# A change to a kernel

A Trainium2 kernel in raw Bass. Each change is traced through the code before it is run; then its result is given, and at the end why.

## The inputs

From the reference program:

~~~python
kernel_name = 'mk_recurrent_d1_jaxref_r8_1110f9'
~~~

The reference program's inputs, by name, type and shape:

~~~text
L0_attn_hidden_states: float32 [4, 512, 256]
L0_attn_qkv_w: float32 [3072, 256]
L0_attn_g_w: float32 [2048, 256]
L0_attn_b_w: float32 [16, 256]
L0_attn_gk_w: float32 [16, 256]
L0_attn_conv_w: float32 [3072, 4]
L0_attn_out_norm_w: float32 [128]
L0_attn_o_w: float32 [256, 2048]
L0_ffn_w1: float32 [704, 256]
L0_ffn_w2: float32 [704, 256]
L0_ffn_w3: float32 [256, 704]
~~~

## The kernel

This version passes the check below. Parts that the changes do not touch are left out, as marked.

~~~python
from contextlib import ExitStack
import concourse.bass as bass
from concourse import mybir
F32 = mybir.dt.float32
BF16 = mybir.dt.bfloat16
I32 = mybir.dt.int32
ALU = mybir.AluOpType
ACT = mybir.ActivationFunctionType
AX = mybir.AxisListType
P = 128
NB = 4
HG = 4
NC = 4
SEQ = NC * P
NG = 4
NI = NB * NG
D = 256
KD = D // P
F = 704
FM = 6
# ... lines 21 to 26 stand in the diff
C_CAU, C_IND, C_THREE = 834, 962, 1474
C_END = C_THREE + P
class Count:
    def __init__(self, sem, per, step=1, start=0):
        self.sem, self.per, self.step, self.start = sem, per, step, start
    def after(self, n, k):
        return (n * self.per + k) * self.step + self.start
def wait(eng, count, n, k):
# ... lines 35 to 59 stand in the diff
        for s in CORE:
            if s[0] == "L":
                yield s, c, 0
            elif s[0] == "R":
                yield (s, c - 1, 0) if c else (s, NC - 1, -1)
# ... lines 65 to 71 stand in the diff
        for name, j, shift in STEPS:
            n = k + shift
            if name in stages and not (isinstance(n, int) and not 0 <= n < NI):
                stages[name](n, (parity + shift) % 2, j)
    body(-1, 1)
    body(0, 0)
    with eng.Fori(0, (NI - 2) // 2) as i:
        body(2 * i + 1, 1)
        body(2 * i + 2, 0)
    body(NI - 1, 1)
    body(NI, 0)
RSQRT_STEPS = 3 + 3 * NEWTON
def rsqrt_steps(dve, sem, done, x, h, y, t):
    dve.wait_ge(sem, done)
    dve.tensor_scalar(h, x, -0.5, None, ALU.mult).then_inc(sem, 1)
    dve.tensor_scalar(y.bitcast(I32), x.bitcast(I32), 1, None, ALU.arith_shift_right).then_inc(sem, 1)
    dve.wait_ge(sem, done + 2)
    dve.tensor_scalar(y.bitcast(I32), y.bitcast(I32), -1.0, RSQRT_SEED, ALU.mult, ALU.add).then_inc(sem, 1)
    for i in range(NEWTON):
        dve.wait_ge(sem, done + 3 + 3 * i)
        dve.tensor_tensor(t, y, y, ALU.mult).then_inc(sem, 1)
        dve.wait_ge(sem, done + 4 + 3 * i)
        dve.tensor_tensor(t, t, h, ALU.mult).then_inc(sem, 1)
        dve.wait_ge(sem, done + 5 + 3 * i)
        dve.scalar_tensor_tensor(y, t, 1.5, y, ALU.add, ALU.mult).then_inc(sem, 1)
def attention_kernel(nc, x, wa, cw, bgk, wo, onw, w1t, w2t, w3t, cst, rows, diag, tri_d, out):
    ctx = ExitStack()
    with ctx:
        def sb(name, shape, dt=F32):
            return ctx.enter_context(nc.sbuf_tensor(name, shape, dt))
        def two(name, cols, dt=F32):
            return [sb(f"{name}{j}", [P, cols], dt) for j in range(2)]
        xnT = sb("xnT", [P, KD, NB * SEQ])
        acc = sb("acc", [P, NB * NC * D])
        cs = sb("cs", [P, C_ALL])
# ... lines 107 to 110 left out
        GX = sb("GX", [P, NC, HG * P], BF16)
        eG, eGC, wK = sb("eG", [P, NI * 16]), sb("eGC", [P, NI * 16]), sb("wK", [P, NI * 16])
# ... lines 113 to 137 stand in the diff
            return ctx.enter_context(nc.semaphore(name))
        def heads(t, c=None):
            a = t[:, :] if c is None else t[:, c * SEQ:(c + 1) * SEQ]
            return a.rearrange("p (h t) -> p h t", h=HG)
        def halves(t, c, odd, w):
            a = t[:, c * SEQ:(c + 1) * SEQ] if not isinstance(t, bass.AP) else t
            return a.rearrange("p (g a u) -> p g a u", a=2, u=w)[:, :, odd, :]
        def each(v, n=P):
            return v.unsqueeze(2).to_broadcast([P, v.shape[1], n])
        ident = cs[:, C_ID:C_ID + P]
# ... lines 148 to 156 left out
        with nc.Block() as block:
# ... lines 158 to 175 left out
            @block.gpsimd
            def _(pool):
# ... lines 178 to 187 stand in the diff
                    pool.tensor_copy(cau[:, c * P:(c + 1) * P], c0[:, C_CAU - C_ALL:C_CAU - C_ALL + P]).then_inc(s_init, 1)
                pool.tensor_copy(one3[:, :], c0[:, C_THREE - C_ALL:C_THREE - C_ALL + P]).then_inc(s_init, 1)
# ... lines 190 to 249 left out
            def _(act):
# ... lines 251 to 257 left out
                act.wait_ge(s_cum, 1)
                act.activation(eG[:, :], banks[1][:, 0:256], ACT.Exp).then_inc(s_eg, 1)
# ... lines 260 to 265 stand in the diff
                for q in range(8):
                    kk, tq = q // 4, q % 4
# ... lines 268 to 281 left out
                pe.wait_ge(s_g, 10)
                for q, src in enumerate((Gs, Gs, Hs, Hs)):
# ... lines 284 to 296 stand in the diff
        def wait_bank(pe, name, n):
            j, m = RING_AT[name] - BANKS, n
            while True:
                if j < 0:
                    j, m = j + len(RING), m - 1
                    if isinstance(m, int) and m < 0:
                        return
                use = RING[j]
                here = use is not None
# ... lines 306 to 312 stand in the diff
            @block.tensor
            def _(pe):
                def project(n, p, t):
                    name = f"P{t}" if t < 6 else f"G{t - 6}"
                    if t in (0, 2, 6):
# ... lines 318 to 338 stand in the diff
                        wait(pe, C[ready], n, k)
                        wait_bank(pe, name, n)
                        t = src[p] if isinstance(src, list) else src
                        for c in range(NC):
                            mm = pe.transpose(bank(name)[:, c * P:(c + 1) * P], t[:, c * P:(c + 1) * P], ident)
                        mm.then_inc(C[done].sem, 1)
# ... lines 345 to 353 stand in the diff
                    wait(pe, C["sq"], n, 2 + c)
                    if c == 0:
# ... lines 356 to 359 left out
                    mm.then_inc(C["sqp"].sem, 1)
# ... lines 361 to 380 left out
                    mm.then_inc(C["otp"].sem, 1)
# ... lines 382 to 389 left out
                def half(t, c, odd, w):
                    a = halves(t, c or 0, odd, w)
                    n = a.shape[1] // HG
                    return [a[:, h * n:(h + 1) * n, :] for h in range(HG)]
                def pair(b, h, o):
# ... lines 395 to 436 stand in the diff
                    if c == 0:
# ... lines 438 to 440 left out
                    pe.matmul(bO[:, :], KT[p][:, c * P:(c + 1) * P], S[:, :], start=True, stop=True).then_inc(C["ks"].sem, 1)
                def rb(n, p, c):
                    if c:
                        wait(pe, C["rr"], n, c)
                    else:
                        wait(pe, C["vn"], n, 1)
# ... lines 447 to 454 stand in the diff
                    wait(pe, C["pt"], n, c + 1)
                    if c:
                        wait(pe, C["qt"], n, c)
                    else:
                        wait(pe, C["oe"], n, 0)
                    for h in range(HG):
# ... lines 461 to 467 stand in the diff
                        return
                    wait(pe, C["kh"], n, c + 1)
# ... lines 470 to 482 stand in the diff
            def _(act):
                def conv_start(n, p, t):
                    if t == 0:
# ... lines 486 to 493 stand in the diff
                    if t < 2:
                        wait(act, C["gate"], n - 1, HG)
                    act.activation(th[t % 2][:, :], cacc[t % 2][:, :], ACT.Tanh, scale=0.5).then_inc(C["th"].sem, 1)
                def gate_tanh(n, p, h):
                    wait(act, C["proj"], n, 7 + h)
                    if h < 2:
                        wait(act, C["silu"], n, 6)
                    else:
# ... lines 502 to 521 stand in the diff
                    act.activation(PT[p][:, c * SEQ:(c + 1) * SEQ], bank(f"E{c}")[:, :], ACT.Exp).then_inc(C["e"].sem, 1)
# ... lines 523 to 526 left out
                    act.activation(gr[:, :], bank(f"QR{c}")[:, :], ACT.Exp).then_inc(C["eq"].sem, 1)
                def lc(n, p, c):
                    wait(act, C["x32"], n, c + 1)
                    act.mul(halves(X32, 0, 0, 32), bX[:, 0:256].rearrange("p (g u) -> p g u", u=32), -1.0).then_inc(C["xe32"].sem, 1)
                def le(n, p, c):
                    wait(act, C["x64"], n, c + 1)
# ... lines 533 to 549 stand in the diff
                    last.then_inc(C["fs"].sem, 1)
                bodies(act, dict(P=conv_start, H=silu_tanh, G=gate_tanh, GS=gram_scaled, TK=k_rows, TV=v_rows, E=decay,
                                  QR=row_decay, OT=scale_out, Lc=lc, Le=le, Lf=lf, Rb=rb, Rc=rc))
# ... lines 553 to 560 stand in the diff
                        dve.scalar_tensor_tensor(a[:, d:SEQ], b[:, 0:SEQ - d], cwt[:, t, 3 - d:4 - d], a[:, d:SEQ],
                                                 ALU.mult, ALU.add).then_inc(C["conv"].sem, 1)
                def silu(n, p, t):
# ... lines 564 to 576 left out
                    dve.scalar_tensor_tensor(dst, a, 1.0, b, ALU.add, ALU.mult).then_inc(C["silu"].sem, 1)
                def gate(n, p, h):
                    wait(dve, C["th"], n, 7 + h)
                    wait(dve, C["ot"], n - 2, 4)
# ... lines 581 to 615 stand in the diff
                    t = PT[p][:, c * SEQ:(c + 1) * SEQ]
                    dve.scalar_tensor_tensor(t, bank(f"QK{c}")[:, :], rk[p][:, c:c + 1], t,
                                             ALU.mult, ALU.mult).then_inc(C["pt"].sem, 1)
                def la(n, p, c):
                    wait(dve, C["x16"], n, c + 1)
                    neg = cs[:, C_NEG:C_NEG + 64].unsqueeze(1).to_broadcast([P, HG, 64])
                    dve.tensor_tensor(halves(Xf, 0, 0, 16).rearrange("p (h m) u -> p h m u", h=HG),
                                      bX[:, 0:256].rearrange("p (h m u) -> p h m u", h=HG, m=4),
# ... lines 624 to 648 stand in the diff
                    if c < NC - 1:
                        wait(dve, C["su"], n, c + 1)
                        if c == 0:
                            dve.tensor_copy(S[:, :], bS[:, :]).then_inc(C["s"].sem, 1)
                        else:
                            wait(dve, C["s"], n, c)
                            for h in range(HG):
                                j = 4 * c + h
                                s = S[:, h * P:(h + 1) * P]
                                last = dve.scalar_tensor_tensor(s, s, dec[p][:, j:j + 1], bS[:, h * P:(h + 1) * P],
                                                                ALU.mult, ALU.add)
                            last.then_inc(C["s"].sem, 1)
# ... lines 661 to 677 stand in the diff
                    sg = SG[p][:, :].rearrange("p (h t) -> p h t", h=HG)[:, :, c * P:(c + 1) * P]
                    dve.scalar_tensor_tensor(heads(OT[c % 2]), bank(f"OT{c}")[:, :].rearrange("p (h t) -> p h t", h=HG),
                                             wv[:, 0:1], sg, ALU.mult, ALU.mult).then_inc(C["ot"].sem, 1)
                def add_out(n, p, c):
# ... lines 682 to 688 stand in the diff
                def square_k(n, p, t):
                    if t:
# ... lines 691 to 693 left out
                    pool.tensor_tensor(sqr[:, :], KT[p][:, :], KT[p][:, :], ALU.mult).then_inc(C["sq"].sem, 1)
# ... lines 695 to 699 left out
                    pool.tensor_tensor(sqr[:, :], q, q, ALU.mult).then_inc(C["sq"].sem, 1)
# ... lines 701 to 711 left out
                def invert_blocks(n, p, _):
# ... lines 713 to 731 left out
                    for a, src in ((0, blkU[:, :, :].rearrange("p r t -> p t r")), (1, blkU[:, :, :])):
                        for half, mcol in ((0, C_EVEN), (1, C_ODD)):
                            last = pool.tensor_tensor(blkO[:, a, :, 16 * half:16 * half + 16], src,
# ... lines 735 to 751 stand in the diff
                    pool.tensor_tensor(heads(Kh[c % 2]), k, each(wk[p][:, 4 * c:4 * c + 4]), ALU.mult).then_inc(C["kh"].sem, 1)
                def square_o(n, p, c):
                    wait(pool, C["oe"], n, c + 1)
# ... lines 755 to 767 stand in the diff
                def row_parts(n):
                    wait(sp, C["ep"], n - 1, 4)
                    wait(sp, C["qrp"], n - 1, 3)
                    i = n % NI
                    for a in range(3):
                        g = rows[bass.ds(i * 16, 16), a, :].rearrange("(o r) t -> o r t", o=1)
                        sp.dma_start(GX[a:a + 1].rearrange("p c (h t) -> p (c h) t", h=HG), g).then_inc(C["rowl"].sem, 16)
                        h = rows[bass.ds(256 + i * 16, 16), a, :].rearrange("(c h) t -> h c t", h=HG)
                        sp.dma_start(HX[3 + 4 * a:7 + 4 * a], h).then_inc(C["rowl"].sem, 16)
                def out_weights(n):
                    wait(sp, C["outp"], n - 1, 4)
                    sp.dma_start(wot[:], wo[bass.ds(n % NG, 1)].rearrange("a p h d -> (a p) h d")).then_inc(C["wol"].sem, 16)
                def blocks_out(n, p):
                    wait(sp, C["bp"], n, 4)
                    for b in range(8):
                        src = BP[p][16 * b:16 * b + 16, :].rearrange("p (u t) -> p u t", t=P)[:, :, 16 * b:16 * b + 16]
                        dst = diag.rearrange("(u b) r t -> b r u t", b=8)[b]
                        sp.dma_start(dst, src).then_inc(C["dgw"].sem, 16)
# ... lines 786 to 821 stand in the diff
                with sp.Fori(0, (NI - 2) // 2) as i:
                    body(2 * i + 1, 1)
                    out_weights(2 * i + 1)
# ... lines 825 to 838 stand in the diff
        tg = [Kh[j][:, 0:D] for j in range(2)]
        ug = [OT[j][:, 0:D] for j in range(2)]
# ... lines 841 to 890 left out
                def split(b):
                    at = bass.ds(b * SEQ, SEQ)
                    r = xnT[:, :, at]
                    for j in range(3):
                        if j:
                            dve.wait_ge(f_lo, b * 5 + 2 * j)
                        dve.tensor_copy(parts[j][:, :, at], r).then_inc(f_lo, 1)
                        if j < 2:
                            dve.wait_ge(f_lo, b * 5 + 2 * j + 1)
                            dve.tensor_tensor(r, r, parts[j][:, :, at], ALU.subtract).then_inc(f_lo, 1)
# ... lines 901 to 979 left out
def kernel(**inputs):
# ... lines 981 to 992 left out
        "wa": tiles.reshape(NG, NT, P, KD, P).transpose(0, 4, 1, 3, 2),
# ... lines 994 to 1002 left out
    args = {k[3:]: nc.dram_tensor(k, v.shape, mb.dt.from_np(v.dtype), kind="ExternalInput").ap() for k, v in arrays.items()}
    args["rows"] = nc.dram_tensor("rows", (4 * P, 3, P), BF16, kind="Internal").ap()
    args["diag"] = nc.dram_tensor("diag", (P, 16, 16), F32, kind="Internal").ap()
    args["tri_d"] = nc.dram_tensor("tri_d", (P, 2, 16, 32), F32, kind="Internal").ap()
# ... lines 1007 to 1010 left out
~~~

## The check

Each version is built for the chip and then run in the instruction-level simulator with its race detector on. The run must end, and the outputs must be finite and agree with the reference within bounds. A version can fail by a data race, a semaphore race, a deadlock, NaN or inf, wrong values, a read of memory that it has not written, or a refusal by the build. The simulator fills memory that was never written with NaN and refuses most reads of bytes that still belong to an earlier tile.

## Change 1, to the kernel above

~~~diff
--- before.py
+++ after.py
@@ -21,6 +21,7 @@
 FR = F - (FM - 1) * P
 NT = 2 * HG + 2
 RSQRT_SEED = float(0x5F3759DF)
+OUT_EPS = 1e-5
 NEWTON = 3
 C_ID, C_TRI, C_STR, C_ONES, C_EYE, C_NEG, C_EVEN, C_ODD = 0, 128, 256, 384, 512, 768, 832, 833
 C_ALL = 834
@@ -35,25 +36,31 @@
     v = count.after(n, k)
     if not isinstance(v, int) or v > count.start:
         eng.wait_ge(count.sem, v)
-RING = [
-    ("P0", "conv", 3, 0), ("P1", "conv", 6, 0), ("SK", "nk", 1, 0), ("GR", "gh", 1, 0), ("TV", "vn", 1, 0),
-    ("TK", "kn", 1, 0), ("GT", "gr", 1, 0), ("E0", "e", 1, 0), ("E1", "e", 2, 0), ("E2", "e", 3, 0),
-    ("E3", "e", 4, 0), ("P2", "conv", 9, 0), ("P3", "conv", 12, 0), ("OT0", "ot", 1, 1), ("P4", "conv", 15, 0),
-    ("OUT0", "acc", 1, 1), ("P5", "conv", 18, 0), ("OT1", "ot", 2, 1), ("SQ0", "nq", 1, 0), ("OUT1", "acc", 2, 1),
-    ("QK0", "pt", 1, 0), ("QK1", "pt", 2, 0), ("OT2", "ot", 3, 1), ("QK2", "pt", 3, 0), ("OUT2", "acc", 3, 1),
-    ("QK3", "pt", 4, 0), ("OT3", "ot", 4, 1), ("QR1", "eq", 1, 0), ("QR2", "eq", 2, 0), ("OUT3", "acc", 4, 1),
-    ("QR3", "eq", 3, 0), ("G0", "gate", 1, 0), ("G1", "gate", 2, 0), ("G2", "gate", 3, 0), ("G3", "gate", 4, 0),
-    None,
-]
-RING_AT = {u[0]: j for j, u in enumerate(RING) if u}
-BANKS = 3
 CORE = "La . Ra . Lb . Lc . Rb . Ld . Le . Rc . Lf .".split()
 FILL = [
-    ["P0", "P1", "H0", "H1 SK", "GR", "TV", "TK GS", "GT E0", "E1"],
-    ["FN E2", "E3", "P2", "P3 H2", "OT0 H3", "P4", "OUT0 H4", "P5", "OT1 H5"],
-    ["SQ0 SQ1", "OUT1", "SQ2 SQ3", "QK0", "QK1", "OT2 IV", "QK2", "OUT2", "QK3"],
-    ["OT3", "QR1 QR2", "OUT3", "QR3", "G0", "G1", "G2", "G3", ""],
+    ["P0", "P1", "", "C0", "H0 GR", "C1 SK", "H1 P2", "GS TV", "TK GT"],
+    ["FN E0", "E1", "P3", "C2 E2", "H2 E3", "C3 OT0", "H3", "OUT0", "OT1 P4"],
+    ["OUT1", "P5", "IV", "C4", "H4 OT2", "C5", "H5 OUT2", "SQ0 OT3", "SQ1 OUT3 G0"],
+    ["SQ2 QK0", "SQ3", "QK1", "QK2 QR1", "QR2 G1", "QK3 QR3", "G2", "G3", ""],
 ]
+BACK = ("FN", "OT", "OUT")
+FREED = {"P": ("raw", 6), "SK0": ("nk", 1), "GR0": ("gh", 1), "TV0": ("vn", 1), "TK0": ("kn", 1), "GT0": ("gr", 1),
+         "E": ("e", 4), "OT": ("ot", 4), "OUT": ("acc", 4), "SQ0": ("nq", 1), "QK": ("pt", 4), "QR": ("eq", 3),
+         "G": ("gate", 4)}
+BANKS = 3
+def ring():
+    uses = []
+    for stage in " ".join(" ".join(f) for f in FILL).split():
+        name = stage.rstrip("0123456789")
+        j = int(stage[len(name):] or 0)
+        if name in FREED:
+            uses.append((stage, FREED[name][0], j if name == "QR" else j + 1, name in BACK))
+        elif f"{name}{j}" in FREED:
+            uses.append((f"{name}{j}", FREED[f"{name}{j}"][0], 1, False))
+    return uses + [None] * (-len(uses) % BANKS)
+RING = ring()
+RING_AT = {u[0]: j for j, u in enumerate(RING) if u}
+assert not any(u[3] for u in RING[-BANKS:] if u)
 def steps():
     for c in range(NC):
         gaps = iter(FILL[c])
@@ -65,7 +72,7 @@
             else:
                 for f in next(gaps).split():
                     name = f.rstrip("0123456789")
-                    yield name, int(f[len(name):] or 0), -1 if name in ("FN", "OT", "OUT") else 1
+                    yield name, int(f[len(name):] or 0), -1 if name in BACK else 1
 STEPS = list(steps())
 def bodies(eng, stages):
     def body(k, parity):
@@ -113,25 +120,27 @@
         wv = sb("wv", [P, 1])
         KT, Kn, Vn = two("KT", SEQ), two("Kn", SEQ), two("Vn", SEQ)
         QT, SG, BP, PT = two("QT", 4 * SEQ), two("SG", 4 * SEQ), two("BP", 4 * SEQ), two("PT", 4 * SEQ)
-        rk, cq, so = two("rk", NC), two("cq", 16), two("so", 16)
+        rk, eq2, so = two("rk", NC), two("eq2", 16), two("so", 16)
         wk, sR, dec = two("wk", 16), two("sR", 16), two("dec", 16)
-        T16, U16, OB = sb("T16", [P, 4 * SEQ]), sb("U16", [P, 4 * SEQ]), sb("OB", [P, 4 * SEQ])
-        wt = sb("wt", [P, NT, KD, P])
+        T, U = sb("T", [P, 4 * SEQ]), two("U", 4 * SEQ)
+        OB = sb("OB", [P, 4 * SEQ])
+        wt = sb("wt", [P, 6, KD, P])
         wot = sb("wot", [P, HG, D])
         cwt = sb("cwt", [P, 6, 4])
-        cacc, th = two("cacc", SEQ), two("th", SEQ)
+        xr, cacc, th = two("xr", SEQ), two("cacc", SEQ), two("th", SEQ)
         sqr = sb("sqr", [P, SEQ])
         VT = sb("VT", [P, SEQ])
         gr = sb("gr", [P, SEQ])
         gsb = VT
         Xf, X32, X64 = sb("Xf", [P, SEQ]), sb("X32", [P, SEQ]), sb("X64", [P, HG * 64])
-        T32, U32 = sb("T32", [P, SEQ]), two("U32", SEQ)
-        Rb, Yb, S, o2 = sb("Rb", [P, SEQ]), sb("Yb", [P, SEQ]), sb("S", [P, SEQ]), sb("o2", [P, SEQ])
+        RY = sb("RY", [P, SEQ])
+        S, o2 = sb("S", [P, SEQ]), sb("o2", [P, SEQ])
         Kh, OT = two("Kh", SEQ), two("OT", SEQ)
         blkB, blkU, blkt = sb("blkB", [P, 16, 16]), sb("blkU", [P, 16, 16]), sb("blkt", [P, 64])
         blkO = sb("blkO", [P, 2, 16, 32])
         newton = [sb(f"newton{j}", [P, 16]) for j in range(4)]
-        fo = sb("fo", [P, 16])
+        kx, fx, fo = sb("kx", [P, NC]), sb("fx", [P, 16]), sb("fo", [P, 16])
+        nhalf = sb("nhalf", [P, 16])
         banks = [ctx.enter_context(nc.psum_tensor(f"bank{j}", [P, 512], F32)) for j in range(8)]
         bX, bZ, bO, bY, bS = banks[3:8]
         def sem(name):
@@ -178,10 +187,11 @@
                 for t in (Xf, X32, X64, HX, GX):
                     pool.memset(t[:], 0.0).then_inc(s_init, 1)
                 pool.memset(acc[:, :], 0.0).then_inc(s_init, 1)
-                for t in (T16, U16):
+                for t in (T, *U):
                     pool.memset(t[:, :], 0.0).then_inc(s_init, 1)
+                pool.memset(nhalf[:, :], -0.5).then_inc(s_init, 1)
                 pool.wait_ge(s_c, 32)
-                pool.wait_ge(s_init, 8)
+                pool.wait_ge(s_init, 10)
                 for c in range(NC):
                     pool.tensor_copy(GX[:, c, :], c0[:, C_IND - C_ALL:C_IND - C_ALL + 512]).then_inc(s_init, 1)
                     pool.tensor_copy(HX[:, c, :], c0[:, C_THREE - C_ALL:C_THREE - C_ALL + P]).then_inc(s_init, 1)
@@ -260,6 +270,8 @@
                 act.activation(eGC[:, :], banks[1][:, 256:512], ACT.Exp).then_inc(s_eg, 1)
                 act.wait_ge(s_w, 1)
                 act.activation(wK[:, :], Ws, ACT.Exp).then_inc(s_eg, 1)
+                act.wait_ge(s_eg, 1)
+                act.mul(eG[:, :], eG[:, :], -1.0).then_inc(s_eg, 1)
             @block.tensor
             def _(pe):
                 pe.wait_ge(s_c, 32)
@@ -284,13 +296,13 @@
                     mm = pe.transpose(banks[2][:, q * P:(q + 1) * P], src[:, (q % 2) * P:(q % 2 + 1) * P], ident)
                 mm.then_inc(s_rt, 1)
         C = {name: Count(sem(name), per) for name, per in dict(
-            proj=NT, acc_=6, conv=18, th=6 + HG, silu=6, sq=5, stat=1, sqp=4, nk=RSQRT_STEPS + 4, nq=RSQRT_STEPS + 2,
+            proj=NT, raw=6, conv=18, th=6 + HG, silu=6, sq=5, stat=1, sqp=4, nk=1, kn_=1, ks_=3, nq=1,
             tkp=1, kn=1, tvp=1, vn=1, grp=1, gh=1, gtp=1, gr=1, ep=4, e=4, bp=4, qkp=4, pt=4, qrp=3, eq=3, qt=3,
-            gate=4, sub=33, x16=4, xm=4, z16=4, u32=4, cp=4, x32=4, xe32=4, z32=4, u64=4, x64=4, xe64=4, z64=4, uf=4,
-            ks=3, rr=3, y=4, ye=4, o=4, oe=4, su=3, s=3, kh=3, o2=4, sr=4, nf=RSQRT_STEPS + 4, fs=4, otp=4, ot=4,
+            gate=4, sub=33, x16=4, xm=4, z16=4, u32=4, x32=4, xe32=4, z32=4, u64=4, x64=4, xe64=4, z64=4, uf=4,
+            ks=3, rr=3, y=4, ye=4, o=4, oe=4, su=3, s=3, kh=3, o2=4, sr=4, fx=1, nf=1, clr=4, fs=4, otp=4, ot=4,
             outp=4, acc=4).items()}
         C["outp"].start = 1
-        for name, per in dict(wkv=1, wq=1, wg=1, cl=1, wol=1, rowl=6, dgw=8, dgr=1, tuw=2, tur=16).items():
+        for name, per in dict(wkv=1, wq=1, wg=1, cl=1, wol=1, rowl=6, dgw=8, dgr=1, tuw=2, tr=8, ur=8).items():
             C[name] = Count(sem(name + "_dma"), per, 16)
         def bank(name):
             return banks[RING_AT[name] % BANKS]
@@ -306,7 +318,7 @@
                 if here and isinstance(m, int):
                     here = 2 <= m < NI + 2 if use[3] else m < NI
                 if here:
-                    wait(pe, C[use[1]], m - 2 * use[3], use[2])
+                    wait(pe, C[use[1]], m - 2 if use[3] else m, use[2])
                     return
                 j -= BANKS
         with nc.Block() as block:
@@ -318,21 +330,21 @@
                         wait(pe, C[{0: "wkv", 2: "wq", 6: "wg"}[t]], n, 1)
                     wait_bank(pe, name, n)
                     for kk in range(KD):
-                        mm = pe.matmul(bank(name)[:, :], wt[:, t, kk, :], xnT[:, kk, bass.ds((n // NG) * SEQ, SEQ)],
+                        mm = pe.matmul(bank(name)[:, :], wt[:, t if t < 6 else t - 4, kk, :], xnT[:, kk, bass.ds((n // NG) * SEQ, SEQ)],
                                        start=(kk == 0), stop=(kk == KD - 1))
                     mm.then_inc(C["proj"].sem, 1)
                 def gram(n, p, _):
                     wait(pe, C["silu"], n, 1)
-                    wait_bank(pe, "GR", n)
+                    wait_bank(pe, "GR0", n)
                     for c in range(NC):
                         kc = KT[p][:, c * P:(c + 1) * P]
-                        mm = pe.matmul(bank("GR")[:, c * P:(c + 1) * P], kc, kc, start=True, stop=True)
+                        mm = pe.matmul(bank("GR0")[:, c * P:(c + 1) * P], kc, kc, start=True, stop=True)
                     mm.then_inc(C["grp"].sem, 1)
                 def gram_t(n, p, _):
                     wait(pe, C["gh"], n, 1)
-                    wait_bank(pe, "GT", n)
+                    wait_bank(pe, "GT0", n)
                     for c in range(NC):
-                        mm = pe.transpose(bank("GT")[:, c * P:(c + 1) * P], gsb[:, c * P:(c + 1) * P], ident)
+                        mm = pe.transpose(bank("GT0")[:, c * P:(c + 1) * P], gsb[:, c * P:(c + 1) * P], ident)
                     mm.then_inc(C["gtp"].sem, 1)
                 def rows_of(src, ready, k, name, done):
                     def go(n, p, _):
@@ -345,9 +357,9 @@
                     return go
                 def stats_k(n, p, _):
                     wait(pe, C["sq"], n, 1)
-                    wait_bank(pe, "SK", n)
+                    wait_bank(pe, "SK0", n)
                     for c in range(NC):
-                        mm = pe.matmul(bank("SK")[:, c:c + 1], sqr[:, c * P:(c + 1) * P], cs[:, C_ONES:C_ONES + 1],
+                        mm = pe.matmul(bank("SK0")[:, c:c + 1], sqr[:, c * P:(c + 1) * P], cs[:, C_ONES:C_ONES + 1],
                                        start=True, stop=True)
                     mm.then_inc(C["stat"].sem, 1)
                 def stats_q(n, p, c):
@@ -395,42 +407,41 @@
                     return b[:, o + 64 * h:o + 64 * h + 64]
                 def la(n, p, c):
                     if c == 0:
-                        wait(pe, C["tur"], n, 16)
+                        wait(pe, C["ur"], n, 8)
+                        wait(pe, C["tr"], n, 8)
                     wait(pe, C["xe64"], n, c)
                     for h in range(HG):
-                        mm = pe.matmul(pair(bX, h, 0), heads(BP[p], c)[:, h, :], half(T16, c, 0, 16)[h], start=True, stop=True)
+                        mm = pe.matmul(pair(bX, h, 0), heads(BP[p], c)[:, h, :], half(T, c, 0, 16)[h], start=True, stop=True)
                     mm.then_inc(C["x16"].sem, 1)
                 def lb_(n, p, c):
                     wait(pe, C["xm"], n, c + 1)
                     wait(pe, C["uf"], n, c)
                     for h in range(HG):
-                        pe.matmul(pair(bZ, h, 0), heads(U16, c)[:, h, :], half(Xf, None, 0, 16)[h], start=True, stop=True)
-                        mm = pe.matmul(pair(bZ, h, 256), heads(Xf)[:, h, :], half(U16, c, 1, 16)[h], start=True, stop=True)
+                        pe.matmul(pair(bZ, h, 0), heads(U[p], c)[:, h, :], half(Xf, None, 0, 16)[h], start=True, stop=True)
+                        mm = pe.matmul(pair(bZ, h, 256), heads(Xf)[:, h, :], half(U[p], c, 1, 16)[h], start=True, stop=True)
                     mm.then_inc(C["z16"].sem, 1)
                 def lc(n, p, c):
                     wait(pe, C["u32"], n, c + 1)
-                    wait(pe, C["cp"], n, c + 1)
-                    for h in range(HG):
-                        mm = pe.matmul(pair(bX, h, 0), heads(BP[p], c)[:, h, :], half(T32, None, 0, 32)[h], start=True, stop=True)
+                    for h in range(HG):
+                        mm = pe.matmul(pair(bX, h, 0), heads(BP[p], c)[:, h, :], half(T, c, 0, 32)[h], start=True, stop=True)
                     mm.then_inc(C["x32"].sem, 1)
                 def ld(n, p, c):
                     wait(pe, C["xe32"], n, c + 1)
-                    u = U32[c % 2]
-                    for h in range(HG):
-                        pe.matmul(bZ[0:64, 32 * h:32 * h + 32], heads(u)[:, h, 0:64], heads(X32)[:, h, 0:32], start=True, stop=True)
-                    for h in range(HG):
-                        mm = pe.matmul(pair(bZ, h, 256), heads(X32)[:, h, :], half(u, None, 1, 32)[h], start=True, stop=True)
+                    for h in range(HG):
+                        pe.matmul(bZ[0:64, 32 * h:32 * h + 32], heads(U[p], c)[:, h, 0:64], heads(X32)[:, h, 0:32], start=True, stop=True)
+                    for h in range(HG):
+                        mm = pe.matmul(pair(bZ, h, 256), heads(X32)[:, h, :], half(U[p], c, 1, 32)[h], start=True, stop=True)
                     mm.then_inc(C["z32"].sem, 1)
                 def le(n, p, c):
                     wait(pe, C["u64"], n, c + 1)
                     for h in range(HG):
-                        mm = pe.matmul(bX[64:128, 64 * h:64 * h + 64], heads(BP[p], c)[:, h, 64:128], heads(T32)[:, h, 0:64],
+                        mm = pe.matmul(bX[64:128, 64 * h:64 * h + 64], heads(BP[p], c)[:, h, 64:128], heads(T, c)[:, h, 0:64],
                                        start=True, stop=True)
                     mm.then_inc(C["x64"].sem, 1)
                 def lf(n, p, c):
                     wait(pe, C["xe64"], n, c + 1)
                     for h in range(HG):
-                        mm = pe.matmul(bZ[0:64, 64 * h:64 * h + 64], X64[:, 64 * h:64 * h + 64], heads(U32[c % 2])[:, h, 64:128],
+                        mm = pe.matmul(bZ[0:64, 64 * h:64 * h + 64], X64[:, 64 * h:64 * h + 64], heads(U[p], c)[:, h, 64:128],
                                        start=True, stop=True)
                     mm.then_inc(C["z64"].sem, 1)
                 def ra(n, p, c):
@@ -447,8 +458,8 @@
                     wait(pe, C["uf"], n, c + 1)
                     wait(pe, C["ye"], n, c)
                     for h in range(HG):
-                        rhs = Rb[:, h * P:(h + 1) * P] if c else Vn[p][:, 0:P]
-                        mm = pe.matmul(bY[:, h * P:(h + 1) * P], heads(U32[c % 2])[:, h, :], rhs, start=True, stop=True)
+                        rhs = RY[:, h * P:(h + 1) * P] if c else Vn[p][:, 0:P]
+                        mm = pe.matmul(bY[:, h * P:(h + 1) * P], heads(U[p], c)[:, h, :], rhs, start=True, stop=True)
                     mm.then_inc(C["y"].sem, 1)
                 def rc(n, p, c):
                     wait(pe, C["ye"], n, c + 1)
@@ -461,7 +472,7 @@
                         if c:
                             pe.matmul(bO[:, h * P:(h + 1) * P], heads(QT[p], c)[:, h, :], S[:, h * P:(h + 1) * P],
                                       start=True, stop=False)
-                        mm = pe.matmul(bO[:, h * P:(h + 1) * P], heads(PT[p], c)[:, h, :], Yb[:, h * P:(h + 1) * P],
+                        mm = pe.matmul(bO[:, h * P:(h + 1) * P], heads(PT[p], c)[:, h, :], RY[:, h * P:(h + 1) * P],
                                        start=(c == 0), stop=True)
                     mm.then_inc(C["o"].sem, 1)
                     if c == NC - 1:
@@ -470,13 +481,13 @@
                     if c == 0:
                         wait(pe, C["s"], n, 0)
                     for h in range(HG):
-                        mm = pe.matmul(bS[:, h * P:(h + 1) * P], Kh[c % 2][:, h * P:(h + 1) * P], Yb[:, h * P:(h + 1) * P],
+                        mm = pe.matmul(bS[:, h * P:(h + 1) * P], Kh[c % 2][:, h * P:(h + 1) * P], RY[:, h * P:(h + 1) * P],
                                        start=True, stop=True)
                     mm.then_inc(C["su"].sem, 1)
                 pe.sem_inc(C["outp"].sem, 1)
                 bodies(pe, dict(
                     P=project, G=lambda n, p, t: project(n, p, t + 6), GR=gram, GT=gram_t,
-                    TK=rows_of(KT, "silu", 1, "TK", "tkp"), TV=rows_of(VT, "silu", 2, "TV", "tvp"),
+                    TK=rows_of(KT, "silu", 1, "TK0", "tkp"), TV=rows_of(VT, "silu", 2, "TV0", "tvp"),
                     SK=stats_k, SQ=stats_q, E=exponent, QR=row_g, QK=qk, OT=out_t, OUT=out_proj,
                     La=la, Lb=lb_, Lc=lc, Ld=ld, Le=le, Lf=lf, Ra=ra, Rb=rb, Rc=rc))
             @block.scalar
@@ -486,8 +497,9 @@
                         wait(act, C["cl"], n, 1)
                     wait(act, C["proj"], n, t + 1)
                     wait(act, C["silu"], n, t - 1)
+                    act.copy(xr[t % 2][:, :], bank(f"P{t}")[:, :])
                     act.activation(cacc[t % 2][:, :], bank(f"P{t}")[:, :], ACT.Identity,
-                                   scale=cwt[:, t, 3:4]).then_inc(C["acc_"].sem, 1)
+                                   scale=cwt[:, t, 3:4]).then_inc(C["raw"].sem, 1)
                 def silu_tanh(n, p, t):
                     wait(act, C["conv"], n, 3 * t + 3)
                     wait(act, C["silu"], n, t - 1)
@@ -502,20 +514,20 @@
                         wait(act, C["gate"], n, h - 1)
                     act.activation(th[h % 2][:, :], bank(f"G{h}")[:, :], ACT.Tanh, scale=0.5).then_inc(C["th"].sem, 1)
                 def gram_scaled(n, p, _):
-                    wait(act, C["nk"], n, RSQRT_STEPS + 1)
+                    wait(act, C["kn_"], n, 1)
                     wait(act, C["grp"], n, 1)
                     for c in range(NC):
-                        last = act.activation(gsb[:, c * P:(c + 1) * P], bank("GR")[:, c * P:(c + 1) * P], ACT.Identity,
+                        last = act.activation(gsb[:, c * P:(c + 1) * P], bank("GR0")[:, c * P:(c + 1) * P], ACT.Identity,
                                               scale=rk[p][:, c:c + 1])
                     last.then_inc(C["gh"].sem, 1)
                 def k_rows(n, p, _):
                     wait(act, C["tkp"], n, 1)
                     wait(act, C["kh"], n - 2, 3)
-                    act.copy(Kn[p][:, :], bank("TK")[:, :]).then_inc(C["kn"].sem, 1)
+                    act.copy(Kn[p][:, :], bank("TK0")[:, :]).then_inc(C["kn"].sem, 1)
                 def v_rows(n, p, _):
                     wait(act, C["tvp"], n, 1)
                     wait(act, C["rr"], n - 2, 3)
-                    act.mul(Vn[p][:, :], bank("TV")[:, :], 0.5).then_inc(C["vn"].sem, 1)
+                    act.mul(Vn[p][:, :], bank("TV0")[:, :], 0.5).then_inc(C["vn"].sem, 1)
                 def decay(n, p, c):
                     wait(act, C["ep"], n, c + 1)
                     wait(act, C["o"], n - 2, c + 1)
@@ -533,17 +545,17 @@
                     act.mul(X64[64:128, :], bX[64:128, 0:256], -1.0).then_inc(C["xe64"].sem, 1)
                 def lf(n, p, c):
                     wait(act, C["z64"], n, c + 1)
-                    act.copy(heads(U32[c % 2])[0:64, :, 64:128],
+                    act.copy(heads(U[p], c)[0:64, :, 64:128],
                              bZ[0:64, 0:256].rearrange("p (h u) -> p h u", h=HG)).then_inc(C["uf"].sem, 1)
                 def rb(n, p, c):
                     wait(act, C["y"], n, c + 1)
-                    act.copy(Yb[:, :], bY[:, :]).then_inc(C["ye"].sem, 1)
+                    act.copy(RY[:, :], bY[:, :]).then_inc(C["ye"].sem, 1)
                 def rc(n, p, c):
                     wait(act, C["o"], n, c + 1)
                     wait(act, C["otp"], n - 1, c + 1)
                     act.copy(OB[:, c * SEQ:(c + 1) * SEQ], bO[:, :]).then_inc(C["oe"].sem, 1)
                 def scale_out(n, p, c):
-                    wait(act, C["nf"], n, RSQRT_STEPS + 4)
+                    wait(act, C["nf"], n, 1)
                     for h in range(HG):
                         o = OB[:, c * SEQ + h * P:c * SEQ + (h + 1) * P]
                         last = act.activation(o, o, ACT.Identity, scale=fo[:, 4 * c + h:4 * c + h + 1])
@@ -553,8 +565,8 @@
             @block.vector
             def _(dve):
                 def conv(n, p, t):
-                    wait(dve, C["acc_"], n, t + 1)
-                    a, b = cacc[t % 2], bank(f"P{t}")
+                    wait(dve, C["raw"], n, t + 1)
+                    a, b = cacc[t % 2], xr[t % 2]
                     for d in range(1, 4):
                         if d > 1:
                             wait(dve, C["conv"], n, 3 * t + d - 1)
@@ -581,35 +593,22 @@
                     dve.scalar_tensor_tensor(SG[p][:, h * SEQ:(h + 1) * SEQ], th[h % 2][:, :], 1.0, bank(f"G{h}")[:, :],
                                              ALU.add, ALU.mult).then_inc(C["gate"].sem, 1)
                 def stats_k(n, p, _):
-                    tx, hx, ty, tt = (t[:, 0:NC] for t in newton)
                     wait(dve, C["stat"], n, 1)
-                    dve.tensor_scalar(tx, bank("SK")[:, 0:NC], 4e-6, None, ALU.add).then_inc(C["nk"].sem, 1)
-                    rsqrt_steps(dve, C["nk"].sem, C["nk"].after(n, 1), tx, hx, rk[p][:, :], tt)
-                    wait(dve, C["nk"], n, RSQRT_STEPS + 1)
-                    wait(dve, C["kh"], n - 2, 3)
-                    r = each(rk[p][:, :], HG)
-                    g = bass.ds(n * 16, 16)
-                    def by(t):
-                        return t.rearrange("p (c h) -> p c h", c=NC)
-                    dve.tensor_tensor(by(wk[p][:, :]), by(wK[:, g]), r, ALU.mult).then_inc(C["nk"].sem, 1)
-                    dve.scalar_tensor_tensor(by(sR[p][:, :]), by(eG[:, g]), -1.0, r, ALU.mult, ALU.mult).then_inc(C["nk"].sem, 1)
-                    dve.tensor_copy(dec[p][:, :], eGC[:, g]).then_inc(C["nk"].sem, 1)
+                    dve.tensor_scalar(kx[:, :], bank("SK0")[:, 0:NC], 4e-6, None, ALU.add).then_inc(C["nk"].sem, 1)
                 def gram_cols(n, p, _):
                     wait(dve, C["gtp"], n, 1)
+                    wait(dve, C["kn_"], n, 1)
                     wait(dve, C["qt"], n - 1, 3)
                     for c in range(NC):
-                        last = dve.scalar_tensor_tensor(gr[:, c * P:(c + 1) * P], bank("GT")[:, c * P:(c + 1) * P],
+                        last = dve.scalar_tensor_tensor(gr[:, c * P:(c + 1) * P], bank("GT0")[:, c * P:(c + 1) * P],
                                                         rk[p][:, c:c + 1], cs[:, C_STR:C_STR + P], ALU.mult, ALU.mult)
                     last.then_inc(C["gr"].sem, 1)
                 def stats_q(n, p, c):
                     if c < NC - 1:
                         return
-                    tx, hx, ty, tt = (t[:, :] for t in newton)
                     wait(dve, C["sqp"], n, 4)
-                    dve.tensor_scalar(tx, bank("SQ0")[:, 0:16], 4e-6, None, ALU.add).then_inc(C["nq"].sem, 1)
-                    rsqrt_steps(dve, C["nq"].sem, C["nq"].after(n, 1), tx, hx, ty, tt)
-                    wait(dve, C["nq"], n, RSQRT_STEPS + 1)
-                    dve.tensor_scalar(cq[p][:, :], ty, float(P) ** -0.5, None, ALU.mult).then_inc(C["nq"].sem, 1)
+                    dve.tensor_scalar(eq2[p][:, :], bank("SQ0")[:, 0:16], OUT_EPS * P, OUT_EPS * P * 4e-6,
+                                      ALU.mult, ALU.add).then_inc(C["nq"].sem, 1)
                 def weigh(n, p, c):
                     wait(dve, C["qkp"], n, c + 1)
                     wait(dve, C["bp"], n, c + 1)
@@ -624,25 +623,26 @@
                                       neg.rearrange("p h (m u) -> p h m u", m=4), ALU.mult).then_inc(C["xm"].sem, 1)
                 def lb_(n, p, c):
                     wait(dve, C["z16"], n, c + 1)
-                    dve.tensor_tensor(halves(T32, 0, 0, 16), bZ[:, 0:256].rearrange("p (g u) -> p g u", u=16),
-                                      halves(T16, c, 0, 16), ALU.add)
-                    dve.tensor_tensor(halves(U32[c % 2], 0, 1, 16), bZ[:, 256:512].rearrange("p (g u) -> p g u", u=16),
-                                      halves(U16, c, 1, 16), ALU.add).then_inc(C["u32"].sem, 1)
+                    dve.tensor_tensor(halves(T, c, 0, 16), bZ[:, 0:256].rearrange("p (g u) -> p g u", u=16),
+                                      halves(T, c, 0, 16), ALU.add)
+                    dve.tensor_tensor(halves(U[p], c, 1, 16), bZ[:, 256:512].rearrange("p (g u) -> p g u", u=16),
+                                      halves(U[p], c, 1, 16), ALU.add).then_inc(C["u32"].sem, 1)
                 def ld(n, p, c):
                     wait(dve, C["z32"], n, c + 1)
-                    u = heads(U32[c % 2])
+                    u = heads(U[p], c)
                     z = bZ[:, 256:512].rearrange("p (h m u) -> p h m u", h=HG, m=2)
                     dve.tensor_copy(u[0:32, :, 32:64], z[0:32, :, 0, :])
-                    dve.tensor_copy(heads(T32)[32:64, :, 0:32], bZ[32:64, 0:128].rearrange("p (h u) -> p h u", h=HG))
+                    dve.tensor_copy(heads(T, c)[32:64, :, 0:32], bZ[32:64, 0:128].rearrange("p (h u) -> p h u", h=HG))
                     dve.tensor_copy(u[64:96, :, 96:128], z[64:96, :, 1, :]).then_inc(C["u64"].sem, 1)
                 def ra(n, p, c):
                     if c == 0:
                         return
                     wait(dve, C["ks"], n, c)
                     wait(dve, C["vn"], n, 1)
+                    wait(dve, C["ks_"], n, 3)
                     for h in range(HG):
                         j = 4 * c + h
-                        last = dve.scalar_tensor_tensor(Rb[:, h * P:(h + 1) * P], bO[:, h * P:(h + 1) * P], sR[p][:, j:j + 1],
+                        last = dve.scalar_tensor_tensor(RY[:, h * P:(h + 1) * P], bO[:, h * P:(h + 1) * P], sR[p][:, j:j + 1],
                                                         Vn[p][:, c * P:(c + 1) * P], ALU.mult, ALU.add)
                     last.then_inc(C["rr"].sem, 1)
                 def rc(n, p, c):
@@ -661,17 +661,10 @@
                     wait(dve, C["o2"], n, c + 1)
                     dve.tensor_reduce(so[p][:, 4 * c:4 * c + 4], heads(o2), AX.X, ALU.add).then_inc(C["sr"].sem, 1)
                 def out_factor(n, p, _):
-                    tx, hx, ty, tt = (t[:, :] for t in newton)
                     wait(dve, C["sr"], n, 4)
-                    wait(dve, C["nq"], n, RSQRT_STEPS + 2)
-                    dve.tensor_tensor(tx, so[p][:, :], cq[p][:, :], ALU.mult).then_inc(C["nf"].sem, 1)
-                    wait(dve, C["nf"], n, 1)
-                    dve.scalar_tensor_tensor(tx, tx, 1.0 / P, cq[p][:, :], ALU.mult, ALU.mult).then_inc(C["nf"].sem, 1)
-                    wait(dve, C["nf"], n, 2)
-                    dve.tensor_scalar(tx, tx, 1e-5, None, ALU.add).then_inc(C["nf"].sem, 1)
-                    rsqrt_steps(dve, C["nf"].sem, C["nf"].after(n, 3), tx, hx, ty, tt)
-                    wait(dve, C["nf"], n, RSQRT_STEPS + 3)
-                    dve.tensor_tensor(fo[:, :], ty, cq[p][:, :], ALU.mult).then_inc(C["nf"].sem, 1)
+                    wait(dve, C["nq"], n, 1)
+                    wait(dve, C["nf"], n - 1, 1)
+                    dve.scalar_tensor_tensor(fx[:, :], so[p][:, :], 1.0 / P, eq2[p][:, :], ALU.mult, ALU.add).then_inc(C["fx"].sem, 1)
                 def gated(n, p, c):
                     wait(dve, C["otp"], n, c + 1)
                     wait(dve, C["outp"], n, max(c - 1, 0))
@@ -682,7 +675,7 @@
                     wait(dve, C["outp"], n, c + 1)
                     a = acc[:, bass.ds((n // NG) * (NC * D) + c * D, D)]
                     dve.tensor_tensor(a, bank(f"OUT{c}")[:, 0:D], a, ALU.add).then_inc(C["acc"].sem, 1)
-                bodies(dve, dict(P=conv, H=silu, G=gate, SK=stats_k, GT=gram_cols, SQ=stats_q, QK=weigh,
+                bodies(dve, dict(C=conv, H=silu, G=gate, SK=stats_k, GT=gram_cols, SQ=stats_q, QK=weigh,
                                   La=la, Lb=lb_, Ld=ld, Ra=ra, Rc=rc, FN=out_factor, OT=gated, OUT=add_out))
             @block.gpsimd
             def _(pool):
@@ -735,17 +728,26 @@
                                                       cs[:, mcol:mcol + 1].unsqueeze(2).to_broadcast([P, 16, 16]), ALU.mult)
                             if half:
                                 last.then_inc(sub.sem, 1)
-                def lb_(n, p, c):
-                    wait(pool, C["x16"], n, c + 1)
-                    if c == 0:
-                        wait(pool, C["tur"], n, 16)
-                    one = cs[:, C_ONES:C_ONES + 1].unsqueeze(2).to_broadcast([P, 16, 16])
-                    pool.tensor_tensor(halves(T32, 0, 1, 16), halves(T16, c, 1, 16), one, ALU.mult)
-                    pool.tensor_copy(halves(U32[c % 2], 0, 0, 16), halves(U16, c, 0, 16)).then_inc(C["cp"].sem, 1)
+                def norm_k(n, p, _):
+                    wait(pool, C["nk"], n, 1)
+                    wait(pool, C["rr"], n - 2, 3)
+                    wait(pool, C["s"], n - 2, 3)
+                    pool.tensor_tensor(rk[p][:, :], kx[:, :], nhalf[:, 0:NC], ALU.pow).then_inc(C["kn_"].sem, 1)
+                    r, g = each(rk[p][:, :], HG), bass.ds(n * 16, 16)
+                    def by(t):
+                        return t.rearrange("p (c h) -> p c h", c=NC)
+                    wait(pool, C["kn_"], n, 1)
+                    pool.tensor_tensor(by(wk[p][:, :]), by(wK[:, g]), r, ALU.mult).then_inc(C["ks_"].sem, 1)
+                    pool.tensor_tensor(by(sR[p][:, :]), by(eG[:, g]), r, ALU.mult).then_inc(C["ks_"].sem, 1)
+                    pool.tensor_copy(dec[p][:, :], eGC[:, g]).then_inc(C["ks_"].sem, 1)
+                def norm_o(n, p, _):
+                    wait(pool, C["fx"], n, 1)
+                    wait(pool, C["fs"], n - 1, 4)
+                    pool.tensor_tensor(fo[:, :], fx[:, :], nhalf[:, :], ALU.pow).then_inc(C["nf"].sem, 1)
                 def k_scaled(n, p, c):
                     if c == NC - 1:
                         return
-                    wait(pool, C["nk"], n, RSQRT_STEPS + 4)
+                    wait(pool, C["ks_"], n, 3)
                     wait(pool, C["kn"], n, 1)
                     wait(pool, C["su"], n, c - 1 if c else 0)
                     k = Kn[p][:, c * P:(c + 1) * P].unsqueeze(1).to_broadcast([P, HG, P])
@@ -755,13 +757,22 @@
                     wait(pool, C["sr"], n, c)
                     o = OB[:, c * SEQ:(c + 1) * SEQ]
                     pool.tensor_tensor(o2[:, :], o, o, ALU.mult).then_inc(C["o2"].sem, 1)
-                bodies(pool, dict(H=square_k, SQ=square_q, E=build_b, QR=q_decay, IV=invert_blocks, Lb=lb_, Ra=k_scaled, Rc=square_o))
+                    u = heads(U[p], c)
+                    pool.memset(u[0:32, :, 32:128], 0.0)
+                    pool.memset(u[32:64, :, 64:128], 0.0)
+                    pool.memset(u[64:96, :, 96:128], 0.0)
+                    pool.memset(heads(T, c)[32:64, :, 0:32], 0.0).then_inc(C["clr"].sem, 1)
+                bodies(pool, dict(H=square_k, SQ=square_q, E=build_b, QR=q_decay, IV=invert_blocks, SK=norm_k, FN=norm_o, Ra=k_scaled, Rc=square_o))
             @block.sync
             def _(sp):
                 def weights(n, name, lo, hi):
-                    wait(sp, C["proj"], n - 1, hi)
+                    wait(sp, C["proj"], n - 1, 2 if lo == 0 else NT)
                     sp.dma_start(wt[:, lo:hi], wa[bass.ds(n % NG, 1), :, lo:hi].rearrange("a p t k o -> (a p) t k o")
                                  ).then_inc(C[name].sem, 16)
+                def gate_weights(n):
+                    wait(sp, C["proj"], n, 6)
+                    sp.dma_start(wt[:, 2:6], wa[bass.ds(n % NG, 1), :, 6:NT].rearrange("a p t k o -> (a p) t k o")
+                                 ).then_inc(C["wg"].sem, 16)
                 def taps(n):
                     wait(sp, C["conv"], n - 1, 18)
                     sp.dma_start(cwt[:], cw[bass.ds(n % NG, 1)].rearrange("a p t i -> (a p) t i")).then_inc(C["cl"].sem, 16)
@@ -786,36 +797,36 @@
                     wait(sp, C["dgw"], n, 8)
                     wait(sp, C["sub"], n - 1, 34 - 1)
                     sp.dma_start(blkB[:], diag).then_inc(C["dgr"].sem, 16)
-                def inverses(n):
+                def store_inverses(n):
                     wait(sp, C["sub"], n, 33)
-                    if not (isinstance(n, int) and n == 0):
-                        wait(sp, C["tur"], n - 1, 16)
+                    wait(sp, C["ur"], n - 1, 8)
+                    wait(sp, C["tr"], n - 1, 8)
                     for a in range(2):
                         sp.dma_start(tri_d[:, a], blkO[:, a]).then_inc(C["tuw"].sem, 16)
                     wait(sp, C["tuw"], n, 2)
-                    wait(sp, C["z16"], n - 1, 4)
-                    wait(sp, C["u32"], n - 1, 4)
-                    wait(sp, C["cp"], n - 1, 4)
-                    for a, t in enumerate((T16, U16)):
-                        for b in range(8):
-                            lo = 32 * (b // 2)
-                            dst = t[16 * b:16 * b + 16, :].rearrange("p (u t) -> p u t", t=P)[:, :, lo:lo + 32]
-                            src = tri_d[:, a].rearrange("(u b) r t -> b r u t", b=8)[b]
-                            sp.dma_start(dst, src).then_inc(C["tur"].sem, 16)
+                def place_inverses(t, a, name):
+                    for b in range(8):
+                        lo = 32 * (b // 2)
+                        dst = t[16 * b:16 * b + 16, :].rearrange("p (u t) -> p u t", t=P)[:, :, lo:lo + 32]
+                        src = tri_d[:, a].rearrange("(u b) r t -> b r u t", b=8)[b]
+                        sp.dma_start(dst, src).then_inc(C[name].sem, 16)
                 def body(k, p):
-                    n = k + 1
-                    blocks_out(n, (p + 1) % 2)
+                    n, q = k + 1, (p + 1) % 2
                     weights(n + 1, "wkv", 0, 2)
+                    blocks_out(n, q)
+                    gate_weights(n)
+                    taps(n + 1)
+                    store_inverses(n)
+                    wait(sp, C["y"], n - 2, 4)
+                    place_inverses(U[q], 1, "ur")
+                    row_parts(n + 1)
+                    wait(sp, C["x64"], n - 1, 4)
+                    place_inverses(T, 0, "tr")
                     weights(n + 1, "wq", 2, 6)
-                    taps(n + 1)
-                    inverses(n)
-                    row_parts(n + 1)
-                    weights(n + 1, "wg", 6, NT)
                 weights(0, "wkv", 0, 2)
                 taps(0)
                 row_parts(0)
                 weights(0, "wq", 2, 6)
-                weights(0, "wg", 6, NT)
                 out_weights(0)
                 body(-1, 1)
                 body(0, 0)
@@ -825,14 +836,14 @@
                     body(2 * i + 2, 0)
                     out_weights(2 * i + 2)
                 out_weights(NI - 1)
-                for name, m in (("wkv", 1), ("wq", 1), ("wg", 1), ("cl", 1), ("rowl", 6)):
+                for name, m in (("wkv", 1), ("wq", 1), ("cl", 1), ("rowl", 6)):
                     wait(sp, C[name], NI, m)
         FP = FM * P
         raw = [QT[0][:, 0:KD * F], QT[1][:, 0:KD * F], PT[0][:, 0:5 * D], PT[0][0:FR, 5 * D:6 * D]]
         w12 = [t[:, 0:KD * FP // 2].bitcast(BF16).rearrange("p (k f) -> p k f", k=KD) for t in (PT[1], SG[0])]
         lowt = BP[0][:, 0:KD * F]
         q3 = BP[1][:, 0:6 * D].rearrange("p (m d) -> p m d", m=6)
-        parts = [t[:, :].bitcast(BF16).rearrange("p (k t) -> p k t", k=KD) for t in (T16, U16, OB)]
+        parts = [t[:, :].bitcast(BF16).rearrange("p (k t) -> p k t", k=KD) for t in (T, U[0], OB)]
         hid = [QT[m // 3][:, (m % 3) * SEQ:(m % 3 + 1) * SEQ] for m in range(6)]
         xin = [Kn[j][:, 0:D] for j in range(2)]
         fin = [Vn[j][:, 0:D] for j in range(2)]
~~~

### Trace

1. The hunks in order.
 - Constants: adds `OUT_EPS`; `FILL` is rescheduled; `RING` is now generated from `FILL` and `FREED`.
 - Buffers: `cq`→`eq2`; `T16,U16,T32,U32`→`T` and two `U`; `Rb,Yb`→`RY`; `wt` shrinks from 10 to 6 tiles; new `xr`, `kx`, `fx`, `nhalf`.
 - Init: memsets of `T`, both `U` and `nhalf`; `s_init` wait 8→10; `eG` is negated by ACT with a third `s_eg` increment.
 - Counts: `raw`, `kn_`, `ks_`, `fx`, `clr`, `tr`, `ur` added.
 - PE: gate tiles at `t - 4`; triangular stages work in place on `T`, `U[p]`.
 - ACT: copies raw projections to `xr`. DVE: conv moves to stage C; the rsqrt steps go.
 - Pool: `norm_k`, `norm_o` with `ALU.pow`; clearing after `square_o`.
 - SP: gate weights reuse tiles 2:6; inverses are placed separately.

2. Init count. `Xf, X32, X64, HX, GX` give 5, `acc` 6, `T, U0, U1` 9, `nhalf` 10. The wait for 10 agrees. Any later absolute `s_init` wait is left out; the old total was two lower. A wait on the final total could be early, but the block end precedes the main block.

3. `eG` negation. Increments of `s_eg`: eG 1, eGC 2, wK 3, mul 4. `act.wait_ge(s_eg, 1)` is reached after three activations on the in-order ACT queue; only that engine is shown raising it, so value 1 means eG is done. Any other user of eG in this block would be in left-out lines. The sign is then `eG*r` = old `-eG*r`, so `sR` agrees.

4. Ring. Generated order: P0, P1, GR0, SK0, P2, TV0, TK0, GT0, E0, E1, P3, E2, E3, OT0, OUT0, OT1, P4, OUT1, P5, OT2, OUT2, SQ0, OT3, OUT3, G0, QK0, QK1, QK2, QR1, QR2, G1, QK3, QR3, G2, G3: 35, padded to 36. H, C, GS, FN, IV, SQ1 to SQ3 are dropped properly. `"QR"` frees at j=1..3 of `eq=3`, as before. The last three are G2, G3, None, so the assert holds. Could PE deadlock on a bank? P2 at index 4 shares bank 1 with P1 and waits `raw` 2; ACT raises raw for P1 without needing P2. P4 (16) waits on OUT... index 13 OT0, `ot` 1. OT0 on DVE needs SG and `otp`. G0 (24) waits SQ0 (21), `nq` 1, needing `sqp` 4.

5. SQ0 holds four matmul stages: SQ0 and SQ1 in chunk 2, SQ2 and SQ3 in chunk 3. G0 is placed in the same entry as SQ1, before `SQ2` and `SQ3`. PE's G0 calls `wait_bank(pe, "G0", n)`, which goes to index 24-3=21 and emits `wait(pe, C["nq"], n, 1)`. Is `nq` raised before? DVE `stats_q` returns unless c is 3, then `wait(dve, C["sqp"], n, 4)`. `sqp` 4 comes from PE's SQ3, issued after G0 on the same queue. This would be a cycle, if the index is right; the indices need checking.

6. Recount of the ring by bank. 0 P0, 1 P1, 2 GR0 (entry "H0 GR"), 3 SK0 ("C1 SK"), 4 P2, 5 TV0 ("GS TV"), 6 TK0, 7 GT0, 8 E0, 9 E1, 10 P3, 11 E2, 12 E3, 13 OT0, 14 OUT0, 15 OT1, 16 P4. Chunk 2: 17 OUT1, 18 P5, then IV, C4 none, 19 OT2, 20 OUT2. The entry "SQ0 OT3": 21 SQ0, 22 OT3. The entry "SQ1 OUT3 G0": SQ1 has neither "SQ" nor "SQ1" in FREED, so none; 23 OUT3, 24 G0. Bank of 24 is 0, bank of 21 is 0. So G0 indeed follows SQ0 in the same bank.

7. Does any way round exist? In `wait_bank`, `here` is true for an integer m in 0..NI-1, since `use[3]` is False for SQ0, and for a loop expression. Then the wait is `nq` at n·1+1. For n=0 that is 1 > start 0, so it is emitted. The question is whether `project` calls it: `G=lambda n, p, t: project(n, p, t + 6)`, name `G0`, and `wait_bank(pe, name, n)` stands outside the `if t in (0, 2, 6)`. 8. Following the first trip, `body(-1, 1)`, n=0. PE issues SQ0 (`sqp` 1) and SQ1 (`sqp` 2), OUT3 is skipped since its n is -2, and then G0 waits for `nq` ≥ 1. On DVE the stages SQ0, SQ1 and SQ2 return; only SQ3 raises `nq`, and it first waits for `sqp` ≥ 4. PE's SQ2 and SQ3, which would raise `sqp` to 3 and 4, sit behind G0 on the PE queue. No other printed line raises `nq`; the old rsqrt increments are gone and the only one left is the `tensor_scalar` into `eq2`. Each engine waits for the other. In the old kernel all four SQ stages preceded QK1, the stage that followed SQ0 in its bank, so that was safe.

9. Other places before that point. `xr[t % 2]` is written after `silu` t-1, hence after the conv of t-2: closed. The bank's release through `raw` follows both the copy and the scaled activation on ACT, and the increment rides on the second. ACT's in-order queue leaves the completion of the unsignalled copy resting on order; both read the same bank, and `xr` visibility and the bank's release depend on it.

10. Weights: `gate_weights(n)` waits `proj` n, 6. PE raises `proj` 6 at P5, earlier in `STEPS` than G0. `weights(n+1, "wq", 2, 6)` waits all ten of n, so tiles 2:6 are free. SP's body waits for no gate tile's `proj` until then.

11. `norm_k`: `nhalf` is -0.5 by memset, `kx` is written before `nk` and `kn_` is waited before reading `rk`. All operands are SBUF, so Pool's lack of PSUM access is met. The Trainium skill does not say whether Pool has a power operation; this is a residual build risk.

12. `norm_o` algebra: `eq2 = eps·P·(q+4e-6)`, `fx = so/P + eq2`, the old factor `cq·rsqrt(so·cq²/P + eps)` with cq² = 1/(P(q+4e-6)) reduces to `rsqrt(so/P + eps·P(q+4e-6))`. The two agree.

13. In-place `T`: `lb_` adds into block columns that `la` read; `z16` follows `x16` on PE. `clr` is never waited directly. For `U[p]`, the placing DMA waits `y` of n-2, while Pool's clearing follows `o2` of n-2; the DMA columns `lo:lo+32` are diagonal blocks and the cleared ones lie above them, so bytes differ.

14. Weighing: step 8 holds on every schedule, in the first body, before most of the chunk work runs. The power operation at the build is only a possibility. The forecast is a hang with PE at G0 on `nq`.

Verdict before the run: it deadlocks (chance of passing: 4 in 100).

### Result

The version failed with a data race.

~~~text
RaceCondition: Single-core race (core 0)
WRITE(VT) without proper synchronization with prior op WRITE(VT) which is DVE instruction #95, but this WRITE is only synchronized with DVE instructions through #94.
Prior Instruction I-3038 : DVE TensorScalarPtr wait:S[th]>=2 out=[dt.float32@VT_set:[[512, 128], [1, 512]]] in=[dt.float32@th1_set:[[512, 128], [1, 512]], 1, dt.float32@cacc1_set:[[512, 128], [1, 512]]] op0=AluOpType.add reverse0=False op1=AluOpType.mult reverse1=False apply_transpose=False is_tensor_scalar_addr=False is_scalar_tensor_tensor=True is_tensor_tensor_scan=False negate_second_output=False  update:S[silu]++1
Current Instruction I-2239 : ACT Activation wait:S[grp]>=1 out=[dt.float32@VT_set:[[512, 128], [1, 128]]] in=[dt.float32@bank2_set:[[512, 128], [1, 128]], 0, dt.float32@rk0_set:[[4, 128], [1, 1]], 0] func=ActivationFunctionType.Identity 
~~~

## Trying a fix

DVE #95, `silu` for t=1, writes VT; ACT `gram_scaled` writes the same bytes through `gsb = VT`, synchronized only through #94. Change 1's FILL puts SK before H1, so `kn_` proves nothing about that silu. It also puts GS before TV, so VT may be overwritten before its transpose. Waiting for `tvp` would deadlock: TV0 follows GR0 in bank 2 and waits `gh`, which GS raises. The Gram matrix needs other storage. `gr` fits without space: it is free at `qt` 3 of n-1, and `gram_cols` rewrites it after `gtp`. Step 5 correctly found a further fault: G0 waits `nq` while SQ2 and SQ3, which feed `sqp` 4, stand behind it. QK0 would inherit that bank if G0 alone moved, so the SQ stages move ahead.

~~~diff
--- before.py
+++ after.py
@@ -41,6 +41,6 @@
     ["P0", "P1", "", "C0", "H0 GR", "C1 SK", "H1 P2", "GS TV", "TK GT"],
     ["FN E0", "E1", "P3", "C2 E2", "H2 E3", "C3 OT0", "H3", "OUT0", "OT1 P4"],
-    ["OUT1", "P5", "IV", "C4", "H4 OT2", "C5", "H5 OUT2", "SQ0 OT3", "SQ1 OUT3 G0"],
-    ["SQ2 QK0", "SQ3", "QK1", "QK2 QR1", "QR2 G1", "QK3 QR3", "G2", "G3", ""],
+    ["OUT1", "P5", "IV", "C4", "H4 OT2", "C5", "H5 OUT2", "SQ0 SQ1 OT3", "SQ2 SQ3 OUT3 G0"],
+    ["QK0", "", "QK1", "QK2 QR1", "QR2 G1", "QK3 QR3", "G2", "G3", ""],
 ]
 BACK = ("FN", "OT", "OUT")
@@ -132,5 +132,5 @@
         VT = sb("VT", [P, SEQ])
         gr = sb("gr", [P, SEQ])
-        gsb = VT
+        gsb = gr
         Xf, X32, X64 = sb("Xf", [P, SEQ]), sb("X32", [P, SEQ]), sb("X64", [P, HG * 64])
         RY = sb("RY", [P, SEQ])
@@ -516,4 +516,5 @@
                 def gram_scaled(n, p, _):
                     wait(act, C["kn_"], n, 1)
+                    wait(act, C["qt"], n - 1, 3)
                     wait(act, C["grp"], n, 1)
                     for c in range(NC):
~~~

VT is no longer written by ACT, and `gr` passes from Pool through `qt` to ACT, then through `gh`, PE and `gtp` to DVE. The ring order and its padding stay the same, each chunk keeps nine gaps, and all four SQ stages precede G0, so `nq` can rise. SBUF does not grow. Left-out waits in `square_q` and `silu`, and the untested `ALU.pow` and clearing code, remain the main risks. Chance of passing: 66 in 100.

The patched version failed with a data race.

~~~text
RaceCondition: Serialization hazard (Pool instruction with Q7 core 2 writing SBUF partitions 32-47 then Pool instruction with Q7 core 0 writing SBUF partitions 32-47): the earlier instruction is Pool instruction #91 and engine Pool is only synchronized with Pool instructions through #82 when the current instruction issues; two Q7 cores both reading, or both writing, the same 16 SBUF partitions at the same time can corrupt data and hang the Pool engine (seen on trn2 hardware). Make the Pool engine wait for the earlier instruction's completion before it issues the current one.
Earlier instruction:
I-4161 :  PL TensorTensor wait:S[oe]>=1 out=[dt.float32@o2_set:[[512, 128], [1, 512]]] in=[dt.float32@OB_set:[[2048, 128], [1, 512]], dt.float32@OB_set:[[2048, 128], [1, 512]]] op=AluOpType.mult  update:S[o2]++1
Current instruction:
[cut]
~~~

### A second try, on top of the first

The first two faults no longer show; the run now reaches chunk clearing, which they hid. Pool #91 is the `square_o` multiplication: it starts at partition 0, so core 2 writes `o2` on partitions 32-47. The current instruction is cut, but core 0 on 32-47 fits `pool.memset(u[32:64, :, 64:128], 0.0)`, because cores count from the operand's start partition. Pool is synchronized only through #82. Change 1 added these memsets without an own-engine wait. The same slip lies at 64-95, and again behind the last memset, where the next full-height Pool operation gives 32-47 to core 2. One wait on `o2` before the clearing and one on `clr` after it separate both sides. Among themselves the memsets keep cores 0 and 1 on each shared group, so they need none.

~~~diff
--- before.py
+++ after.py
@@ -760,8 +760,10 @@
                     pool.tensor_tensor(o2[:, :], o, o, ALU.mult).then_inc(C["o2"].sem, 1)
                     u = heads(U[p], c)
+                    wait(pool, C["o2"], n, c + 1)
                     pool.memset(u[0:32, :, 32:128], 0.0)
                     pool.memset(u[32:64, :, 64:128], 0.0)
                     pool.memset(u[64:96, :, 96:128], 0.0)
                     pool.memset(heads(T, c)[32:64, :, 0:32], 0.0).then_inc(C["clr"].sem, 1)
+                    wait(pool, C["clr"], n, c + 1)
                 bodies(pool, dict(H=square_k, SQ=square_q, E=build_b, QR=q_decay, IV=invert_blocks, SK=norm_k, FN=norm_o, Ra=k_scaled, Rc=square_o))
             @block.sync
~~~

Each wait names an increment that Pool has already issued, so neither can deadlock. With per-item counts of four, chunk c gives value 4n + c + 1 for both, also for the last chunk of the previous item. The `o2` wait covers #91 and everything before it; the `clr` wait covers all four memsets. What remains is a later fault hidden so far, in the placing DMAs, the loop or the final block. Chance of passing: 80 in 100.

The patched version passed the check.

The last run confirms all the patches together; no hunk ran alone, and the patched version was not run on a chip. They cure the faults and keep the change. Given up: Pool's clearing no longer overlaps `square_o` or the next Pool work, and ACT's Gram scaling now waits for `qt` of n-1. "The Gram matrix needs other storage" is false: `TV` and then `GS` placed before `P2`, with a `tvp` wait, would also separate the uses. `GS` has to move too: `P2` would then follow `GR0` in its bank and wait `gh`, while ACT's `P2` stage ahead of `GS` would wait for that projection. Pool's reads of `gr` and its raising of `qt` stand in left-out lines, so the first try's claim that `gr` is free at `qt` 3 rests on the wait that `gram_cols` already had and on the last run.

## Why change 1 failed

Two uses of one buffer by different engines need a semaphore path from the first writer and its readers to the second writer. The Trainium skill's architecture page says engines synchronize only through semaphores, so a chip would be harmed: V and Gram overwrite one another. `TV0` at index 5 waits `gh`, so the V transposes always started after the Gram write. In the first kernel, "H1 SK" put the V `silu` before `nk`, and ACT's `TV`, which waits `tvp`, came before `GS`.

The second message has its own rule. Pool's queue order does not hold one Q7 core back for another: by the Trainium skill's GPSIMD page, a core starts the next instruction once its own share is done. Since cores are counted from the operand's start partition, starts at 32 and 64 hand those rows to different cores than a start at 0. The old `lb_` on Pool used full-height operands.

The trace in hindsight. No step visited `gsb = VT`. Step 6 listed `GR0` at 2 and `TV0` at 5 but asked only about `G0`. Setting "C1 SK", "H1 P2", "GS TV" beside `gsb = VT`, and asking which DVE work `kn_` covers, would have shown the race.

The cycle in steps 5 to 8 recounts correctly. It never showed in a run, because the race in the same body comes earlier. Step 14 erred in ranking it first. The patched version does not have it: the ring order is unchanged, but `SQ2` and `SQ3` now precede `G0`.

Step 13 noted that `clr` is never waited, then tested only the DMA's bytes. It did not ask which cores serve a memset that starts at partition 32 or 64, which is where the second run failed. It also left PE's `half(T, c, 0, 16)` untested, which spans cleared bytes of rows 32 to 63; the last run reported nothing there. The build risk of step 11 did not materialise. Step 1 calls the `s_eg` increment on the `eG` negation the third; it is the fourth, as step 3 counts.

To carry over. When a change reorders stages, list every buffer with two names and check that the semaphores its second writer waits on, taken together, still come after the first writer and its readers. Recompute which ring entry each bank wait now lands on. Where a new Pool instruction starts at another partition than an earlier or later Pool instruction, so that different cores serve the same 16 partitions, check for a wait between the two.
